# TensorE completion signalling in the shared-expert and routed-expert stages (gate/up, down, transposes)

A Trainium2 kernel in raw Bass, reviewed for correctness before it was run.

## The reference

~~~python
import numpy as np
import jax
import jax.numpy as jnp
def _softmax(x, axis=-1):
    return jax.nn.softmax(x, axis=axis)
def _gelu(x):
    return jax.nn.gelu(x, approximate=True)
def _silu(x):
    return jax.nn.silu(x)
def _sigmoid(x):
    return jax.nn.sigmoid(x)
def _layernorm(x, axis=-1, eps=1e-05):
    m = jnp.mean(x, axis=axis, keepdims=True)
    v = jnp.var(x, axis=axis, keepdims=True)
    return (x - m) / jnp.sqrt(v + eps)
def _scatter_add(tgt, idx, src, axis=0):
    return tgt.at[idx].add(src)
def _segment_sum(src, seg, n):
    return jax.ops.segment_sum(src, seg, n)
kernel_name = 'mk_seq_preln_d1_jaxref_r8_cb44a8'
def setup_inputs(seed: int=0):
    np.random.seed(seed)
    _w = jnp.asarray
    def _L0_attn_setup():
        import jax, jax.numpy as jnp
        import numpy as np
        FEATS = 128
        HEAD = 16
        HEAD_DIM = FEATS // HEAD
        EPS = 1e-12
        def _l2norm(t):
            n = jnp.sqrt(jnp.sum(t * t, axis=-1, keepdims=True))
            return t / jnp.maximum(n, EPS)
        key = jax.random.key(seed)
        ks = jax.random.split(key, 10)
        s = 0.02
        inp = {'x': jax.random.normal(ks[0], (4, 256, FEATS), dtype=jnp.float32), 'Wq': jax.random.normal(ks[1], (FEATS, FEATS), dtype=jnp.float32) * s, 'bq': jnp.zeros((FEATS,), dtype=jnp.float32), 'Wk': jax.random.normal(ks[2], (FEATS, FEATS), dtype=jnp.float32) * s, 'bk': jnp.zeros((FEATS,), dtype=jnp.float32), 'Wv': jax.random.normal(ks[3], (FEATS, FEATS), dtype=jnp.float32) * s, 'bv': jnp.zeros((FEATS,), dtype=jnp.float32), 'Wo': jax.random.normal(ks[4], (FEATS, FEATS), dtype=jnp.float32) * s, 'bo': jnp.zeros((FEATS,), dtype=jnp.float32), 'm': jnp.full((HEAD,), 0.5, dtype=jnp.float32)}
        return inp
    _L0_attn_in = _L0_attn_setup()
    def _L0_ffn_setup():
        import jax, jax.numpy as jnp
        import numpy as np
        B, S, H = (2, 256, 128)
        N, F, SF, K = (16, 128, 512, 1)
        key = jax.random.key(seed)
        ks = jax.random.split(key, 7)
        std = 0.02
        return {'hidden_states': jax.random.normal(ks[0], (B, S, H), dtype=jnp.float32), 'router_w': jax.random.normal(ks[1], (N, H), dtype=jnp.float32) * std, 'gate_up_proj': jax.random.normal(ks[2], (N, H, 2 * F), dtype=jnp.float32) * std, 'down_proj': jax.random.normal(ks[3], (N, F, H), dtype=jnp.float32) * std, 'shared_gate_w': jax.random.normal(ks[4], (SF, H), dtype=jnp.float32) * std, 'shared_up_w': jax.random.normal(ks[5], (SF, H), dtype=jnp.float32) * std, 'shared_down_w': jax.random.normal(ks[6], (H, SF), dtype=jnp.float32) * std}
    _L0_ffn_in = _L0_ffn_setup()
    _d = {'L0_attn_x': _L0_attn_in['x'], 'L0_attn_Wq': _L0_attn_in['Wq'], 'L0_attn_bq': _L0_attn_in['bq'], 'L0_attn_Wk': _L0_attn_in['Wk'], 'L0_attn_bk': _L0_attn_in['bk'], 'L0_attn_Wv': _L0_attn_in['Wv'], 'L0_attn_bv': _L0_attn_in['bv'], 'L0_attn_Wo': _L0_attn_in['Wo'], 'L0_attn_bo': _L0_attn_in['bo'], 'L0_attn_m': _L0_attn_in['m'], 'L0_ffn_router_w': _L0_ffn_in['router_w'], 'L0_ffn_gate_up_proj': _L0_ffn_in['gate_up_proj'], 'L0_ffn_down_proj': _L0_ffn_in['down_proj'], 'L0_ffn_shared_gate_w': _L0_ffn_in['shared_gate_w'], 'L0_ffn_shared_up_w': _L0_ffn_in['shared_up_w'], 'L0_ffn_shared_down_w': _L0_ffn_in['shared_down_w']}
    _x0 = _d['L0_attn_x']
    _d['L0_attn_x'] = jax.random.normal(jax.random.fold_in(jax.random.key(seed), 1), (4, 1024, 128), dtype=_x0.dtype)
    del _x0
    return _d
def reference(L0_attn_x, L0_attn_Wq, L0_attn_bq, L0_attn_Wk, L0_attn_bk, L0_attn_Wv, L0_attn_bv, L0_attn_Wo, L0_attn_bo, L0_attn_m, L0_ffn_router_w, L0_ffn_gate_up_proj, L0_ffn_down_proj, L0_ffn_shared_gate_w, L0_ffn_shared_up_w, L0_ffn_shared_down_w):
    def _L0_attn_ref(x, Wq, bq, Wk, bk, Wv, bv, Wo, bo, m):
        import jax, jax.numpy as jnp
        import numpy as np
        FEATS = 128
        HEAD = 16
        HEAD_DIM = FEATS // HEAD
        EPS = 1e-12
        def _l2norm(t):
            n = jnp.sqrt(jnp.sum(t * t, axis=-1, keepdims=True))
            return t / jnp.maximum(n, EPS)
        b, n, f = x.shape
        def proj(W, bias):
            y = x @ W + bias
            return y.reshape(b, n, HEAD, HEAD_DIM).transpose(0, 2, 1, 3)
        q = _l2norm(proj(Wq, bq))
        k = _l2norm(proj(Wk, bk))
        v = proj(Wv, bv)
        sim = jnp.einsum('bhid,bhjd->bhij', q, k)
        sigma_m = jax.nn.sigmoid(m).reshape(1, HEAD, 1, 1)
        scaling = jnp.asarray(n, dtype=x.dtype) ** sigma_m
        attn = sim / scaling
        out = jnp.einsum('bhij,bhjd->bhid', attn, v)
        out = out.transpose(0, 2, 1, 3).reshape(b, n, f)
        return out @ Wo + bo
    def _L0_ffn_ref(hidden_states, router_w, gate_up_proj, down_proj, shared_gate_w, shared_up_w, shared_down_w):
        import jax, jax.numpy as jnp
        import numpy as np
        B, S, H = (2, 256, 128)
        N, F, SF, K = (16, 128, 512, 1)
        b, s, h = hidden_states.shape
        hidden = hidden_states.reshape(-1, h)
        t = hidden.shape[0]
        logits = hidden @ router_w.T
        top_vals, top_idx = jax.lax.top_k(logits, K)
        scores = jnp.full_like(logits, -jnp.inf)
        scores = scores.at[jnp.arange(t)[:, None], top_idx].set(top_vals)
        scores = jax.nn.sigmoid(scores.astype(jnp.float32)).astype(hidden.dtype)
        routed_in = hidden[None, :, :] * scores.T[:, :, None]
        gate_up = jnp.einsum('nth,nhf->ntf', routed_in, gate_up_proj)
        gate, up = jnp.split(gate_up, 2, axis=-1)
        routed_out = jnp.einsum('ntf,nfh->nth', up * jax.nn.silu(gate), down_proj)
        expert_sum = routed_out.sum(axis=0)
        shared = jax.nn.silu(hidden @ shared_gate_w.T) * (hidden @ shared_up_w.T) @ shared_down_w.T
        return (shared + expert_sum).reshape(b, s, h)
    x = L0_attn_x
    x = x + _L0_attn_ref(_layernorm(x, axis=-1), L0_attn_Wq, L0_attn_bq, L0_attn_Wk, L0_attn_bk, L0_attn_Wv, L0_attn_bv, L0_attn_Wo, L0_attn_bo, L0_attn_m)
    x = x + _L0_ffn_ref(_layernorm(x, axis=-1), L0_ffn_router_w, L0_ffn_gate_up_proj, L0_ffn_down_proj, L0_ffn_shared_gate_w, L0_ffn_shared_up_w, L0_ffn_shared_down_w)
    return x
_drawn_inputs = setup_inputs
def setup_inputs(seed=0):
    import zlib
    import numpy as np
    out = dict(_drawn_inputs(seed))
    spreads = {'L0_attn_bq': (0.0, 0.392),
     'L0_attn_bk': (0.0, 0.1),
     'L0_attn_bv': (0.0, 0.1),
     'L0_attn_bo': (0.0, 0.1),
     'L0_attn_m': (0.5, 0.6)}
    factors = {'L0_ffn_router_w': 8.0,
     'L0_ffn_gate_up_proj': 8.0,
     'L0_ffn_down_proj': 8.0,
     'L0_ffn_shared_gate_w': 4.85,
     'L0_ffn_shared_up_w': 4.812,
     'L0_ffn_shared_down_w': 4.825}
    for name, (base, spread) in spreads.items():
        noise = np.random.default_rng([zlib.crc32(name.encode()), seed]).standard_normal(out[name].shape)
        drawn = base * np.exp(spread * noise) if base else spread * noise
        out[name] = jnp.asarray(drawn.astype(out[name].dtype))
    for name, factor in factors.items():
        out[name] = (out[name] * factor).astype(out[name].dtype)
    return out
~~~

## The kernel before

This version passed the check below.

Parts that the change does not touch are left out, as marked.

~~~python
from contextlib import ExitStack
import numpy as np
import concourse.bass as bass
from concourse import mybir
ALU = mybir.AluOpType
ACT = mybir.ActivationFunctionType
AX = mybir.AxisListType
F32 = mybir.dt.float32
F32R = mybir.dt.float32r
I32 = mybir.dt.int32
P = 128
def build_block(nc, x, Wq, bq, Wk, bk, Wv, bv, Wo, bo, m, router_w, gate_up, down, shared_gate, shared_up,
                shared_down, out):
    B, S, D = x.shape
    HEADS = m.shape[0]
    HD = D // HEADS
    E, _, F2 = gate_up.shape
    F = F2 // 2
    SF = shared_gate.shape[0]
    T = B * S
    NT = T // P
    TB = S // P
    Q = 4
    NQ = NT // Q
    QB = TB // Q
    KC = SF // P
    NG = -(-(NT + E - 1) // Q)
    SLOT_TILES = NG * Q
    SLOTS = SLOT_TILES * P
    QKV = 3 * D
    W = D + 1
    QRING = 2
    RING = 3
    EPS = 1e-5
    EC = 4
    C1 = 5
    ZERO_LOADS = 8
    ZW = SLOT_TILES * W // ZERO_LOADS
    POOL_FINAL = NQ - 4
    POOL_QUADS = 5
    EARLY = NQ - 2
    assert D == P and F == P and QB == 2 and NG == 12 and KC == 4
    x_slots = nc.dram_tensor("x_slots", (SLOTS, W), F32, kind="Internal").ap()
    y_rows = nc.dram_tensor("y_rows", (1 + T + SLOTS, D), F32, kind="Internal").ap()
    x_rows = x.rearrange("b (j p) d -> p (b j) d", p=P)
    out_rows = out.rearrange("b (j p) d -> p (b j) d", p=P)
    with ExitStack() as ctx:
        def sb(name, shape, dt=F32):
            return ctx.enter_context(nc.sbuf_tensor(name, shape, dt))
        def sem(name):
            return ctx.enter_context(nc.semaphore(name))
# ... lines 52 to 61 left out
        w_o = sb("w_o", [P, D])
        ident = sb("ident", [P, P])
        before = sb("before", [P, P])
        ones = sb("ones", [P, P])
# ... lines 66 to 68 left out
        sgT = sb("sgT", [P, 2, SF], F32R)
        suT = sb("suT", [P, 2, SF], F32R)
        sdT = sb("sdT", [P, 2, KC * D], F32R)
        w_gu = sb("w_gu", [P, 2, E, F2], F32R)
        w_dn = sb("w_dn", [P, E, D])
        sg_act = sb("sg_act", [P, 2, 512])
        s_act = sb("s_act", [P, 2, 512])
        s_spl = sb("s_spl", [P, 2, 2, 512], F32R)
        yT = sb("yT", [P, 512])
        top = sb("top", [P, NT])
        score = sb("score", [P, NT])
# ... lines 80 to 93 left out
        PARTS = (slice(0, Q * EARLY), slice(Q * EARLY, NT))
# ... lines 95 to 101 left out
        with ExitStack() as attention:
            def sb_a(name, shape, dt=F32):
                return attention.enter_context(nc.sbuf_tensor(name, shape, dt))
# ... lines 105 to 122 left out
            rw_in = sb_a("rw_in", [E, D])
            sg_in = sb_a("sg_in", [P, KC, D])
            su_in = sb_a("su_in", [P, KC, D])
            sd_in = sb_a("sd_in", [P, SF])
        xgT = sb("xgT", [P, 2, 2, Q * P], F32R)
        e_actT = sb("e_actT", [P, 2, Q * P])
        xg = sb("xg", [P, 2, Q, W])
        eg_act = sb("eg_act", [P, 2, Q, F])
        e_act = sb("e_act", [P, 2, Q, F])
        yg = sb("yg", [P, SLOT_TILES, D])
        home = sb("home", [P, SLOT_TILES], I32)
        away = sb("away", [P, SLOT_TILES])
        past = sb("past", [1, SLOT_TILES, E])
        bank = [ctx.enter_context(nc.psum_tensor(f"bank{i}", [P, 512], F32)) for i in range(4)]
        pair = ctx.enter_context(nc.psum_tensor("quad_banks", [P, 4, 512], F32))
        ps_xT, ps_qy, ps_vk, ps_log = bank
        ps_yT, ps_y = bank[0], bank[1]
        ps_gT, ps_aT, ps_yg = bank[3], bank[1], bank[2]
        setup_bank = bank[3]
        ld_x = [sem(f"ld_x{c}") for c in range(NQ)]
# ... lines 143 to 166 left out
        hs_pool, scat = sem("hs_pool"), sem("scat")
        s_gu_mm, s_silu, s_act_rdy, s_hi, s_spl_rdy, s_dn_mm = (
            sem("s_gu_mm"), sem("s_silu"), sem("s_act_rdy"), sem("s_hi"), sem("s_spl_rdy"), sem("s_dn_mm"))
        yT_sb, yT_mm, y_free = sem("yT_sb"), sem("yT_mm"), sem("y_free")
        xg_ld = [sem("xg_ld0"), sem("xg_ld1")]
        gT_mm, gT_sb, e_gu_mm, e_silu, e_act_rdy = (
            sem("gT_mm"), sem("gT_sb"), sem("e_gu_mm"), sem("e_silu"), sem("e_act_rdy"))
        gT_hi = sem("gT_hi")
        aT_mm, aT_sb, e_dn_mm, yg_rdy = sem("aT_mm"), sem("aT_sb"), sem("e_dn_mm"), sem("yg_rdy")
        away_rdy, home_rdy, back = sem("away_rdy"), sem("home_rdy"), sem("back")
        ld_y = [sem(f"ld_y{c}") for c in range(NQ)]
# ... lines 178 to 182 left out
        STEPS = NQ + 3
        SPLIT_STEPS = (2, 4, 6, 8)
# ... lines 185 to 194 left out
        def slots(dram, g):
            return dram[bass.ds(g * (Q * P), Q * P), :].rearrange("(j p) d -> p j d", p=P)
        def gate_up_banks(par):
            return pair[:, 2 * par:2 * par + 2, :].rearrange("p a (b n) -> p (a b) n", b=2)
        def over_groups(step, eng, filler=lambda k: None):
            step(0, 1, (1, 0))
# ... lines 201 to 213 left out
        def _(sp):
# ... lines 215 to 238 left out
            sp.dma_start(w_dn[:], down.rearrange("e f h -> f e h")).then_inc(ld_wd, 16)
            def load_group(g, par):
                sp.dma_start(xg[:, par], slots(x_slots, g)).then_inc(xg_ld[par], 16)
            def experts(i, par, stages=(3, 2, 1, 0)):
                g = i * 2 + par
                if 0 in stages:
                    if not (isinstance(i, int) and g < 2):
                        sp.wait_ge(gT_mm, g - 1)
                        sp.wait_ge(home_rdy, g - 1)
                    load_group(g, par)
            sp.wait_ge(scat, 16 * NT)
            experts(0, 0, (0,))
# ... lines 251 to 260 left out
        def _(pool):
            g = nc.gpsimd
            g.memset(eps_col[:], EPS)
            g.memset(zero_col[:], 0.0).then_inc(k_col, 1)
            g.memset(ident[:], 0.0)
            g.memset(before[:], 1.0)
            g.memset(ones[:], 1.0)
# ... lines 268 to 271 left out
            pool.wait_ge(z_done, 1)
            g.affine_select(out=ident[:], in_=ident[:], compare_op=ALU.not_equal, fill=1.0, base=0,
                            pattern=[[-1, P]], channel_multiplier=1).then_inc(k_id, 1)
            g.affine_select(out=before[:], in_=before[:], compare_op=ALU.is_gt, fill=0.0, base=0,
# ... lines 276 to 353 left out
        def _(act):
# ... lines 355 to 370 left out
            def norm_h(c):
                act.wait_ge(rstd2, c + 1)
                for t in tiles(c):
                    last = a.activation(h_rows[:, t, 0:D], xres[:, t, :], ACT.Identity, bias=nm2[:, t:t + 1],
                                        scale=rs2[:, t:t + 1])
                last.then_inc(h_rdy, 1)
            def xT_copy(c):
                act.wait_ge(xT_mm, turn_no["x", c])
# ... lines 379 to 411 left out
            def weights_hi(n):
                act.wait_ge(su_mm, n + 1)
                dst = (sgT, suT, sdT, rwT)[n][:, 0]
                a.copy(dst, setup_bank[:, 0:dst.shape[1]]).then_inc(su_cp, 1)
            def take_scores(i):
                act.wait_ge(top_rdy, i + 1)
                a.activation(score[:, PARTS[i]], top[:, PARTS[i]], ACT.Sigmoid).then_inc(score_rdy, 1)
            def silu_shared(c, k):
                n = c * KC + k
                act.wait_ge(s_gu_mm, n + 1)
                a.activation(sg_act[:, k % 2], pair[:, 2 * (k % 2)], ACT.Silu).then_inc(s_silu, 1)
            def hi_shared(c, k):
                act.wait_ge(s_act_rdy, c * KC + k + 1)
                if not (isinstance(c, int) and c == 0 and k < 2):
                    act.wait_ge(s_dn_mm, c * KC + k - 1)
                a.copy(s_spl[:, k % 2, 0], s_act[:, k % 2]).then_inc(s_hi, 1)
            act.wait_ge(wc_mm, 1)
            a.copy(w_c[:], pair[:, 0, 0:QKV]).then_inc(wc_rdy, 1)
            std(rs1, mv1, var1, std1, 0)
            xT_copy(1)
# ... lines 432 to 471 left out
            def yT_copy(c):
                act.wait_ge(s_dn_mm, (c + 1) * KC)
                a.copy(yT[:], ps_yT[:]).then_inc(yT_sb, 1)
            def shared(lo, hi):
                if lo > 0:
                    hi_shared(lo, 0)
                    for k in range(2, KC):
                        silu_shared(lo, k)
                        hi_shared(lo, k - 1)
                for c in range(lo + 1, hi):
                    silu_shared(c, 0)
                    hi_shared(c - 1, KC - 1)
                    silu_shared(c, 1)
                    hi_shared(c, 0)
                    yT_copy(c - 1)
                    for k in range(2, KC):
                        silu_shared(c, k)
                        hi_shared(c, k - 1)
                hi_shared(hi - 1, KC - 1)
                if hi < NQ:
                    experts(0, 0, (0,))
                yT_copy(hi - 1)
            def experts(i, par, stages=(3, 2, 1, 0)):
                g = i * 2 + par
                if 0 in stages:
                    act.wait_ge(gT_mm, g + 1)
                    a.copy(xgT[:, par, 0], ps_gT[:]).then_inc(gT_hi, 1)
                if 1 in stages:
                    act.wait_ge(e_gu_mm, g)
                    a.activation(eg_act[:, (par - 1) % 2], gate_up_banks((par - 1) % 2)[:, :, 0:F],
                                 ACT.Silu).then_inc(e_silu, 1)
                if 3 in stages:
                    act.wait_ge(e_dn_mm, g - 2)
                    a.copy(yg[:, bass.ds((g - 3) * Q, Q), :], ps_yg[:].rearrange("p (j d) -> p j d", d=D)
                           ).then_inc(yg_rdy, 1)
            shared(0, C1)
# ... lines 508 to 513 left out
        def _(dve):
# ... lines 515 to 520 left out
            def stats(c, st, mv, done):
                for t in tiles(c):
                    last = v.bn_stats(st[:, t, :], xres[:, t, :])
                link(last)
                for t in tiles(c):
                    last = v.bn_aggr(mv[:, t, :], st[:, t, :])
                last.then_inc(done, 1)
            def x_stats(c):
                dve.wait_ge(ld_x[c], 16)
# ... lines 530 to 540 left out
            def take_qkv(c):
# ... lines 542 to 547 left out
                for j, t in enumerate(tiles(c)):
                    if j % 2 == 0:
                        dve.wait_ge(qkv_mm, 2 * c + j // 2 + 1)
                    last = v.scalar_tensor_tensor(out=qkv[:, c % QRING, j, :], in0=pair[:, j, 0:QKV],
                                                  scalar=rs1[:, t:t + 1], in1=b_qkv[:], op0=ALU.mult, op1=ALU.add)
                    if j % 2:
                        last.then_inc(qkv_sb, 1)
            def head_sums(c):
                dve.wait_ge(sq_done, c + 1)
# ... lines 557 to 577 left out
            def weights_lo(n):
                dve.wait_ge(su_cp, n + 1)
                w = (sgT, suT, sdT, rwT)[n]
                v.tensor_tensor(w[:, 1], setup_bank[:, 0:w.shape[2]], w[:, 0].bitcast(F32), ALU.subtract
                                ).then_inc(su_lo, 1)
            def act_shared(c, k):
                dve.wait_ge(s_silu, c * KC + k + 1)
                if not (isinstance(c, int) and c == 0 and k < 2):
                    dve.wait_ge(s_spl_rdy, c * KC + k - 1)
                v.tensor_tensor(s_act[:, k % 2], pair[:, 2 * (k % 2) + 1], sg_act[:, k % 2], ALU.mult
                                ).then_inc(s_act_rdy, 1)
            def lo_shared(c, k):
                dve.wait_ge(s_hi, c * KC + k + 1)
                v.tensor_tensor(s_spl[:, k % 2, 1], s_act[:, k % 2], s_spl[:, k % 2, 0].bitcast(F32), ALU.subtract
                                ).then_inc(s_spl_rdy, 1)
            dve.wait_ge(k_id, 1)
            v.tensor_scalar(center[:], ident[:], -1.0 / D, None, ALU.add).then_inc(center_rdy, 1)
            x_stats(0)
            dve.wait_ge(ach, 1)
# ... lines 597 to 630 left out
                dve.wait_ge(log_mm, t.stop // Q)
                v.tensor_reduce(top[:, t], logits[:, t, :], AX.X, ALU.max).then_inc(top_rdy, 1)
                dve.wait_ge(top_rdy, i + 1)
                v.tensor_tensor(key[i], logits[:, t, :], top[:, t].unsqueeze(2).broadcast_to([P, n, E]), ALU.is_equal
                                ).then_inc(log_read, 1)
                dve.wait_ge(log_read, i + 1)
                link(v.tensor_tensor(key[i], key[i], rank_key[:, t, :], ALU.mult))
                link(v.tensor_reduce(ktop[i][:], key[i], AX.X, ALU.max))
                link(v.tensor_tensor(hot[i][:].rearrange("p e t -> p t e"), key[i],
                                     ktop[i][:].unsqueeze(2).broadcast_to([P, n, E]), ALU.is_equal))
                link(v.tensor_reduce(cnt_part[:, i], hot[i][:], AX.X, ALU.add))
            def count_ahead(i):
                link(v.tensor_tensor_scan(run[i][:].rearrange("p e t -> p (e t)"),
                                          run_mask[i][:].rearrange("p e t -> p (e t)"),
                                          hot[i][:].rearrange("p e t -> p (e t)"), 0.0, ALU.mult, ALU.add))
                link(v.tensor_tensor(run[i][:], run[i][:], hot[i][:], ALU.mult))
                link(v.tensor_reduce(ahead[:, PARTS[i]], run[i][:].rearrange("p e t -> p t e"), AX.X, ALU.add))
            def place(i):
                link(v.tensor_tensor(run[i][:], hot[i][:], base[:, i].unsqueeze(2).broadcast_to([P, E, sizes[i]]),
                                     ALU.mult))
                link(v.tensor_reduce(first[:, PARTS[i]], run[i][:].rearrange("p e t -> p t e"), AX.X, ALU.add))
                v.tensor_tensor(pos[:, PARTS[i]], first[:, PARTS[i]], ahead[:, PARTS[i]], ALU.add).then_inc(pos_rdy, 1)
            dve.wait_ge(k_pool, 2)
            choose(0)
            act_shared(0, 0)
            act_shared(0, 1)
            lo_shared(0, 0)
            count_ahead(0)
            lo_shared(0, 1)
            choose(1)
            v.tensor_tensor(cnt[:], cnt_part[:, 0], cnt_part[:, 1], ALU.add).then_inc(cnt_rdy, 1)
            act_shared(0, 2)
            count_ahead(1)
            dve.wait_ge(cnt_mm, 1)
            link(v.tensor_scalar(tot_i[:], ps_vk[:, 32:32 + E], float(P - 1), None, ALU.add))
            link(v.tensor_scalar(til_i[:], tot_i[:], P.bit_length() - 1, None, ALU.logical_shift_right))
            link(v.tensor_copy(til[:], til_i[:]))
            link(v.tensor_tensor_scan(til_end[:], ones[:, 0:E], til[:], 0.0, ALU.mult, ALU.add))
            link(v.tensor_tensor(base[:, 0], til_end[:], til[:], ALU.subtract))
            link(v.tensor_scalar(base[:, 0], base[:, 0], float(P), -1.0, ALU.mult, ALU.add))
            link(v.tensor_tensor(base[:, 0], ps_vk[:, 0:E], base[:, 0], ALU.add))
            link(v.tensor_tensor(base[:, 1], cnt_part[:, 0], base[:, 0], ALU.add))
            place(0)
            place(1)
            lo_shared(0, 2)
            act_shared(0, 3)
            link(v.tensor_tensor(past[:], til_end[0:1, :].unsqueeze(1).broadcast_to([1, SLOT_TILES, E]), tile_no[:],
                                 ALU.is_le))
            link(v.tensor_reduce(eid_f[:], past[:], AX.X, ALU.add))
            by_group = eid_f[:].rearrange("o (g j) -> o g j", j=Q)
            v.tensor_scalar(eid[:, 3:NG + 3, 0], by_group, float(E - 1), float(D), ALU.min, ALU.mult
                            ).then_inc(eid_rdy, 1)
            v.tensor_scalar(eid[:, 1:NG + 1, 1], by_group, float(E - 1), float(D), ALU.min, ALU.mult
                            ).then_inc(eid_rdy, 1)
            def add_experts(c):
                dve.wait_ge(ld_y[c], 16)
                dve.wait_ge(y_free, c + 2)
                r = xres[:, Q * c:Q * c + Q, :]
                v.tensor_tensor(r, r, h_rows[:, Q * c:Q * c + Q, 0:D], ALU.add).then_inc(fin, 1)
            def add_shared(c):
                dve.wait_ge(yT_mm, c + 1)
                r = xres[:, bass.ds(c * Q, Q), :]
                v.tensor_tensor(r, ps_y[:].rearrange("p (j d) -> p j d", d=D), r, ALU.add).then_inc(y_free, 1)
            def shared(lo, hi):
                if lo > 0:
                    lo_shared(lo, 0)
                    for k in range(2, KC):
                        act_shared(lo, k)
                        lo_shared(lo, k - 1)
                for c in range(lo + 1, hi):
                    act_shared(c, 0)
                    lo_shared(c - 1, KC - 1)
                    act_shared(c, 1)
                    lo_shared(c, 0)
                    act_shared(c, 2)
                    lo_shared(c, 1)
                    add_shared(c - 1)
                    act_shared(c, 3)
                    lo_shared(c, 2)
                lo_shared(hi - 1, KC - 1)
                if hi < NQ:
                    dve.wait_ge(k_ids, 2)
                    experts(0, 0, (0,))
                else:
                    for c in range(POOL_FINAL, NQ - 1):
                        add_experts(c)
                add_shared(hi - 1)
            def experts(i, par, stages=(3, 2, 1, 0)):
                g = i * 2 + par
                if 0 in stages:
                    dve.wait_ge(xg_ld[par], (i + 1) * 16)
                    here = bass.ds(g * Q, Q)
                    v.scalar_tensor_tensor(out=away[:, here], in0=xg[:, par, :, D], scalar=0.0, in1=free_row[:, here],
                                           op0=ALU.is_equal, op1=ALU.mult).then_inc(away_rdy, 1)
                    dve.wait_ge(away_rdy, g + 1)
                    v.tensor_tensor(home[:, here], xg[:, par, :, D], away[:, here], ALU.add).then_inc(home_rdy, 1)
                    dve.wait_ge(gT_hi, g + 1)
                    v.tensor_tensor(xgT[:, par, 1], ps_gT[:], xgT[:, par, 0].bitcast(F32), ALU.subtract
                                    ).then_inc(gT_sb, 1)
                if 1 in stages:
                    dve.wait_ge(e_silu, g)
                    v.tensor_tensor(e_act[:, (par - 1) % 2], gate_up_banks((par - 1) % 2)[:, :, F:F2],
                                    eg_act[:, (par - 1) % 2], ALU.mult).then_inc(e_act_rdy, 1)
                if 2 in stages:
                    dve.wait_ge(aT_mm, g - 1)
                    v.tensor_copy(e_actT[:, par], ps_aT[:]).then_inc(aT_sb, 1)
            shared(0, C1)
            over_groups(experts, dve, lambda k: act_shared(C1, k))
            shared(C1, NQ)
            add_experts(NQ - 1)
        @block.tensor
        def _(pe):
            te = nc.tensor
            pe.wait_ge(k_id, 1)
            def center_weights():
                pe.wait_ge(center_rdy, 1)
                pe.wait_ge(ld_wa, 16 * 3)
                te.matmul(pair[:, 0, 0:QKV], center[:], w_qkv[:], start=True, stop=True).then_inc(wc_mm, 1)
            def turn(src, kind, c):
                n = turn_no[kind, c]
                if kind == "x":
                    pe.wait_ge(ld_x[c], 16)
                else:
                    pe.wait_ge(h_rdy, c + 1)
                if n > 1:
                    pe.wait_ge(xT_sb, n - 1)
                for j, t in enumerate(tiles(c)):
                    last = te.transpose(ps_xT[:, P * j:P * j + P], src[:, t, 0:D], ident[:])
                last.then_inc(xT_mm, 1)
            def project(c):
                if c == 0:
                    pe.wait_ge(wc_rdy, 1)
                pe.wait_ge(xT_sb, turn_no["x", c])
                for j in range(Q):
                    if j % 2 == 0 and c >= 1:
                        pe.wait_ge(qkv_sb, 2 * (c - 1) + j // 2 + 1)
                    last = te.matmul(pair[:, j, 0:QKV], xT[:, c % 2, P * j:P * j + P], w_c[:], start=True, stop=True)
                    if j % 2:
                        last.then_inc(qkv_mm, 1)
            def v_by_k(c):
                b, h = divmod(c, QB)
                if h == 0 and b >= 1:
                    pe.wait_ge(wb_rdy, b)
                pe.wait_ge(v_rdy, c + 1)
                for j in range(Q):
                    last = te.matmul(ps_vk[:, 0:D], qkv[:, c % QRING, j, 2 * D:QKV], qkv[:, c % QRING, j, D:2 * D],
                                     start=(h == 0 and j == 0), stop=(h == QB - 1 and j == Q - 1))
                last.then_inc(vk_mm, 1)
            def fold_wo(b):
                if b == 0:
                    pe.wait_ge(ld_wo, 16 * 2)
                pe.wait_ge(vkm_rdy, b + 1)
                te.matmul(ps_vk[:, D:2 * D], vkm[:, b % 2], w_o[:], start=True, stop=True).then_inc(wb_mm, 1)
            def turn_q(c):
                pe.wait_ge(q_rdy, c + 1)
                if c >= 2:
                    pe.wait_ge(x1_rdy, c - 1)
                if c >= 1:
                    pe.wait_ge(qT_sb, c)
                for j in range(Q):
                    last = te.transpose(ps_qy[:, P * j:P * j + P], qkv[:, c % QRING, j, 0:D], ident[:])
                last.then_inc(qT_mm, 1)
            def attend(c):
                pe.wait_ge(qT_sb, min(c + 2, NQ))
                pe.wait_ge(wb_rdy, c // QB + 1)
                if c >= 1:
                    pe.wait_ge(x1_rdy, c)
                for j in range(Q):
                    last = te.matmul(ps_qy[:, P * j:P * j + P], qT[:, c % RING, P * j:P * j + P], wb[:, c // QB % 2],
                                     start=True, stop=True)
                last.then_inc(y_mm, 1)
            def split_product(out, lhs, rhs):
                te.matmul(out, lhs[:, 0], rhs[:, 0], start=True, stop=False)
                te.matmul(out, lhs[:, 0], rhs[:, 1], start=False, stop=False)
                return te.matmul(out, lhs[:, 1], rhs[:, 0], start=False, stop=True)
            def route(c):
                pe.wait_ge(hT_rdy, c + 1)
                if c == EARLY:
                    pe.wait_ge(log_read, 1)
                for t in tiles(c):
                    last = split_product(ps_log[:, E * t:E * t + E], hT[:, :, P * t:P * t + P], rwT)
                last.then_inc(log_mm, 1)
            def turn_weights(n):
                if n == 0:
                    pe.wait_ge(ld_ws, 16 * 4)
                else:
                    pe.wait_ge(su_lo, n)
                if n == 3:
                    last = te.transpose(setup_bank[:, 0:E], rw_in[:], ident[0:E, 0:E])
                else:
                    for k in range(KC):
                        src = (sg_in[:, k, :], su_in[:, k, :], sd_in[:, P * k:P * k + P])[n]
                        last = te.transpose(setup_bank[:, P * k:P * k + P], src, ident[:])
                last.then_inc(su_mm, 1)
            def gate_up_shared(c, k):
                n = c * KC + k
                if not (isinstance(c, int) and n < 2):
                    pe.wait_ge(s_act_rdy, n - 1)
                h = hT[:, :, bass.ds(c * 512, 512)]
                split_product(pair[:, 2 * (k % 2)], sgT[:, :, P * k:P * k + P], h)
                split_product(pair[:, 2 * (k % 2) + 1], suT[:, :, P * k:P * k + P], h).then_inc(s_gu_mm, 1)
            def down_shared(c, k):
                pe.wait_ge(s_spl_rdy, c * KC + k + 1)
                if k == 0 and not (isinstance(c, int) and c == 0):
                    pe.wait_ge(yT_sb, c)
                w, h = sdT[:, :, D * k:D * k + D], s_spl[:, k % 2]
                te.matmul(ps_yT[:], w[:, 0], h[:, 0], start=(k == 0), stop=False)
                te.matmul(ps_yT[:], w[:, 1], h[:, 0], start=False, stop=False)
                te.matmul(ps_yT[:], w[:, 0], h[:, 1], start=False, stop=(k == KC - 1)).then_inc(s_dn_mm, 1)
            turn(xres, "x", 0)
            turn(xres, "x", 1)
            center_weights()
            for s in range(STEPS):
                if live(s):
                    project(s)
                for c in attended(s):
                    attend(c)
                    if c == NQ - 2:
                        turn(h_rows, "h", c - 1)
                if s == NQ + 1:
                    pe.wait_ge(qkv_sb, 2 * NQ)
                    gate_up_shared(0, 0)
                else:
                    for c in turned(s):
                        turn(h_rows, "h", c)
                    if s == NQ + 2:
                        gate_up_shared(0, 1)
                if live(s - 1):
                    v_by_k(s - 1)
                    turn_q(s - 1)
                if s >= 1 and live(s + 1):
                    turn(xres, "x", s + 1)
                if s < 4:
                    turn_weights(s)
                if s == NQ:
                    fold_wo(NQ // QB - 1)
                for c in turned(s):
                    if c == 0:
                        pe.wait_ge(su_lo, 4)
                    route(c)
                if live(s) and s >= 1 and (s - 1) % 2:
                    fold_wo((s - 1) // 2)
            gate_up_shared(0, 2)
            down_shared(0, 0)
            pe.wait_ge(cnt_rdy, 1)
            te.matmul(ps_vk[:, 0:E], before[:], cnt[:], start=True, stop=True)
            te.matmul(ps_vk[:, 32:32 + E], ones[:], cnt[:], start=True, stop=True).then_inc(cnt_mm, 1)
            gate_up_shared(0, 3)
            down_shared(0, 1)
            def turn_y(c, first=False):
                pe.wait_ge(yT_sb, c + 1)
                pe.wait_ge(y_free, c + 1)
                for j in range(Q):
                    last = te.transpose(ps_y[:, P * j:P * j + P], yT[:, P * j:P * j + P], ident[:])
                last.then_inc(yT_mm, 1)
            def shared(lo, hi):
                if lo > 0:
                    for k in range(2, KC):
                        gate_up_shared(lo, k)
                        down_shared(lo, k - 2)
                for c in range(lo + 1, hi):
                    gate_up_shared(c, 0)
                    down_shared(c - 1, KC - 2)
                    gate_up_shared(c, 1)
                    down_shared(c - 1, KC - 1)
                    gate_up_shared(c, 2)
                    turn_y(c - 1)
                    down_shared(c, 0)
                    gate_up_shared(c, 3)
                    down_shared(c, 1)
                if hi < NQ:
                    experts(0, 0, (0,))
                down_shared(hi - 1, KC - 2)
                down_shared(hi - 1, KC - 1)
                turn_y(hi - 1)
            def columns(g, which):
                _, vals = nc.values_load_multi_w_load_instructions(
                    eid_flat[0:1, bass.ds((g * 2 + which) * Q, Q)], engines=(mybir.EngineType.PE,), min_val=0,
                    max_val=(E - 1) * D,
                    skip_runtime_bounds_check_because="VectorE made them as D * min(a count of experts, E - 1)")
                return vals
            eid_flat = eid[:].rearrange("o g s j -> o (g s j)")
            gu_cols = w_gu[:].rearrange("p s e c -> p s (e c)")
            dn_cols = w_dn[:].rearrange("p e c -> p (e c)")
            def experts(i, par, stages=(3, 2, 1, 0)):
                g = i * 2 + par
                if 0 in stages:
                    pe.wait_ge(xg_ld[par], (i + 1) * 16)
                    if not (isinstance(g, int) and g == 0):
                        pe.wait_ge(gT_sb, g)
                    for j in range(Q):
                        mm = te.transpose(ps_gT[:, P * j:P * j + P], xg[:, par, j, 0:D], ident[:])
                    mm.then_inc(gT_mm, 1)
                if 1 in stages:
                    cols = columns(g, 1)
                    pe.wait_ge(gT_sb, g)
                    for j in range(Q):
                        mm = split_product(gate_up_banks((par - 1) % 2)[:, j, :],
                                           xgT[:, (par - 1) % 2, :, P * j:P * j + P],
                                           gu_cols[:, :, bass.ds(cols[j] * 2, F2)])
                    mm.then_inc(e_gu_mm, 1)
                if 3 in stages:
                    cols = columns(g, 0)
                    pe.wait_ge(aT_sb, g - 2)
                    if not (isinstance(g, int) and g == 3):
                        pe.wait_ge(yg_rdy, g - 3)
                    for j in range(Q):
                        mm = te.matmul(ps_yg[:, P * j:P * j + P], e_actT[:, (par - 3) % 2, P * j:P * j + P],
                                       dn_cols[:, bass.ds(cols[j], D)], start=True, stop=True)
                    mm.then_inc(e_dn_mm, 1)
                if 2 in stages:
                    pe.wait_ge(e_act_rdy, g - 1)
                    if not (isinstance(g, int) and g == 2):
                        pe.wait_ge(aT_sb, g - 2)
                    for j in range(Q):
                        mm = te.transpose(ps_aT[:, P * j:P * j + P], e_act[:, par, j, :], ident[:])
                    mm.then_inc(aT_mm, 1)
            shared(0, C1)
            pe.wait_ge(eid_rdy, 2)
            pe.wait_ge(we_lo, E // EC)
            pe.wait_ge(ld_wd, 16)
            over_groups(experts, pe, lambda k: gate_up_shared(C1, k))
            shared(C1, NQ)
_INS = ["L0_attn_x", "L0_attn_Wq", "L0_attn_bq", "L0_attn_Wk", "L0_attn_bk", "L0_attn_Wv", "L0_attn_bv", "L0_attn_Wo",
        "L0_attn_bo", "L0_attn_m", "L0_ffn_router_w", "L0_ffn_gate_up_proj", "L0_ffn_down_proj",
        "L0_ffn_shared_gate_w", "L0_ffn_shared_up_w", "L0_ffn_shared_down_w"]
def kernel(**inputs):
    import concourse.bacc as bacc
    from concourse.bass_utils import run_bass_kernel_spmd
    nc = bacc.Bacc("TRN2", target_bir_lowering=False, num_devices=1)
    arrays = {name: np.ascontiguousarray(inputs[name]) for name in _INS}
    args = [nc.dram_tensor(name, a.shape, F32, kind="ExternalInput").ap() for name, a in arrays.items()]
    out = nc.dram_tensor("out", arrays["L0_attn_x"].shape, F32, kind="ExternalOutput").ap()
    build_block(nc, *args, out)
    return run_bass_kernel_spmd(nc, [arrays], core_ids=[0]).results[0]["out"]
~~~

## The change

In the shared-expert and routed-expert stages, TensorE now signals the other engines from a drain that follows each batch of matmuls or transposes, instead of from the last matmul of the batch. Each semaphore keeps its name, its increment of 1 and its place in the program. A consumer of `s_gu_mm`, `s_dn_mm`, `yT_mm`, `gT_mm`, `e_gu_mm`, `aT_mm` or `e_dn_mm` therefore sees the count rise only once the whole batch has left the array. The attention stages keep their signals on the last matmul.

~~~diff
--- before.py
+++ after.py
@@ -827,17 +827,19 @@
                 if not (isinstance(c, int) and n < 2):
                     pe.wait_ge(s_act_rdy, n - 1)
                 h = hT[:, :, bass.ds(c * 512, 512)]
                 split_product(pair[:, 2 * (k % 2)], sgT[:, :, P * k:P * k + P], h)
-                split_product(pair[:, 2 * (k % 2) + 1], suT[:, :, P * k:P * k + P], h).then_inc(s_gu_mm, 1)
+                split_product(pair[:, 2 * (k % 2) + 1], suT[:, :, P * k:P * k + P], h)
+                pe.drain().then_inc(s_gu_mm, 1)
             def down_shared(c, k):
                 pe.wait_ge(s_spl_rdy, c * KC + k + 1)
                 if k == 0 and not (isinstance(c, int) and c == 0):
                     pe.wait_ge(yT_sb, c)
                 w, h = sdT[:, :, D * k:D * k + D], s_spl[:, k % 2]
                 te.matmul(ps_yT[:], w[:, 0], h[:, 0], start=(k == 0), stop=False)
                 te.matmul(ps_yT[:], w[:, 1], h[:, 0], start=False, stop=False)
-                te.matmul(ps_yT[:], w[:, 0], h[:, 1], start=False, stop=(k == KC - 1)).then_inc(s_dn_mm, 1)
+                te.matmul(ps_yT[:], w[:, 0], h[:, 1], start=False, stop=(k == KC - 1))
+                pe.drain().then_inc(s_dn_mm, 1)
             turn(xres, "x", 0)
             turn(xres, "x", 1)
             center_weights()
             for s in range(STEPS):
@@ -880,10 +882,10 @@
             def turn_y(c, first=False):
                 pe.wait_ge(yT_sb, c + 1)
                 pe.wait_ge(y_free, c + 1)
                 for j in range(Q):
-                    last = te.transpose(ps_y[:, P * j:P * j + P], yT[:, P * j:P * j + P], ident[:])
-                last.then_inc(yT_mm, 1)
+                    te.transpose(ps_y[:, P * j:P * j + P], yT[:, P * j:P * j + P], ident[:])
+                pe.drain().then_inc(yT_mm, 1)
             def shared(lo, hi):
                 if lo > 0:
                     for k in range(2, KC):
                         gate_up_shared(lo, k)
@@ -918,34 +920,34 @@
                     pe.wait_ge(xg_ld[par], (i + 1) * 16)
                     if not (isinstance(g, int) and g == 0):
                         pe.wait_ge(gT_sb, g)
                     for j in range(Q):
-                        mm = te.transpose(ps_gT[:, P * j:P * j + P], xg[:, par, j, 0:D], ident[:])
-                    mm.then_inc(gT_mm, 1)
+                        te.transpose(ps_gT[:, P * j:P * j + P], xg[:, par, j, 0:D], ident[:])
+                    pe.drain().then_inc(gT_mm, 1)
                 if 1 in stages:
                     cols = columns(g, 1)
                     pe.wait_ge(gT_sb, g)
                     for j in range(Q):
-                        mm = split_product(gate_up_banks((par - 1) % 2)[:, j, :],
+                        split_product(gate_up_banks((par - 1) % 2)[:, j, :],
                                            xgT[:, (par - 1) % 2, :, P * j:P * j + P],
                                            gu_cols[:, :, bass.ds(cols[j] * 2, F2)])
-                    mm.then_inc(e_gu_mm, 1)
+                    pe.drain().then_inc(e_gu_mm, 1)
                 if 3 in stages:
                     cols = columns(g, 0)
                     pe.wait_ge(aT_sb, g - 2)
                     if not (isinstance(g, int) and g == 3):
                         pe.wait_ge(yg_rdy, g - 3)
                     for j in range(Q):
-                        mm = te.matmul(ps_yg[:, P * j:P * j + P], e_actT[:, (par - 3) % 2, P * j:P * j + P],
+                        te.matmul(ps_yg[:, P * j:P * j + P], e_actT[:, (par - 3) % 2, P * j:P * j + P],
                                        dn_cols[:, bass.ds(cols[j], D)], start=True, stop=True)
-                    mm.then_inc(e_dn_mm, 1)
+                    pe.drain().then_inc(e_dn_mm, 1)
                 if 2 in stages:
                     pe.wait_ge(e_act_rdy, g - 1)
                     if not (isinstance(g, int) and g == 2):
                         pe.wait_ge(aT_sb, g - 2)
                     for j in range(Q):
-                        mm = te.transpose(ps_aT[:, P * j:P * j + P], e_act[:, par, j, :], ident[:])
-                    mm.then_inc(aT_mm, 1)
+                        te.transpose(ps_aT[:, P * j:P * j + P], e_act[:, par, j, :], ident[:])
+                    pe.drain().then_inc(aT_mm, 1)
             shared(0, C1)
             pe.wait_ge(eid_rdy, 2)
             pe.wait_ge(we_lo, E // EC)
             pe.wait_ge(ld_wd, 16)
~~~

## The check

The check is the build for the chip, then a run in the instruction-level simulator with its race detector on. The run must end, and the outputs must be finite and agree with the reference within bounds. The ways it can end:

A. it passes
B. a data race: two accesses to the same memory (SBUF, PSUM or DRAM) that nothing orders, a PSUM bank conflict among them
C. a semaphore race: a wait that different increments can meet, or an increment or clear that is not ordered with a wait and can change what the wait sees
D. deadlock or hang: instructions wait on each other for ever, whether the build finds the cycle, the simulator stops, or the run times out
E. NaN or inf turns up in an output or on the way
F. wrong values: finite, but they differ from the reference by more than the check allows
G. a read of memory that was never written or still holds another tile's data, or an access out of bounds
H. the build refuses the kernel: no space, an operand or instruction that the hardware rules do not allow, or a check of the builder such as low-precision accumulation
I. the chip stops the program with an error

## The review, before the run

The arithmetic, operands, PSUM banks and `start`/`stop` flags are the same on both sides. What moves is the instruction that carries seven semaphore increments.

**Does a drain's increment imply completion?** This is the main risk. An increment on a trailing nop would be unsafe, because the sequencer can run it while a matmul is still in flight. The Trainium skill's PSUM page says that a standalone signal belongs on a drain, which waits until the engine is idle. `pe.drain().then_inc(s_gu_mm, 1)` has that form. It covers PSUM writes and also operand reads, so buffer releases hold:
- `xg` is reloaded after `sp.wait_ge(gT_mm, g - 1)`.
- `s_spl` is rewritten after `act.wait_ge(s_dn_mm, c * KC + k - 1)`.

**Placement.** Every drain comes after the last matmul of its batch and outside the `for j` loop, so there is one increment per batch. In `gate_up_shared` it follows both products, so both banks `2 * (k % 2)` and `2 * (k % 2) + 1` are covered. No later line uses the removed `last` or `mm`.

**Counts**, with NT=32, NQ=8, KC=4, NG=12, C1=5:
- `s_gu_mm`: 4 calls for c=0, 16 in `shared(0, C1)`, 2 fillers, and 2+8 in `shared(C1, NQ)`. That is 32, and the last wait is 7*4+3+1 = 32.
- `s_dn_mm`: 2 before the shared stage, 18 in the first span and 12 in the second, again 32. `yT_copy(7)` waits for 32.
- `yT_mm`: `turn_y` runs for c=0..7, so 8. `add_shared(7)` waits for 8.
- `gT_mm`, `e_gu_mm`, `aT_mm`, `e_dn_mm`: one each per group. Stage 0 waits for g+1, stage 1 for g, stage 2 for g-1 and stage 3 for g-2. These match groups g, g-1, g-2 and g-3.

**Semaphore races.** In the code shown, each of the seven semaphores is raised only by TensorE, in program order, and TensorE waits on none of them. No wait gains a second source.

**Deadlock.** A drain depends only on TensorE work already issued, and the waits of that work precede it in the same stream. For example, `pe.wait_ge(s_spl_rdy, ...)` stands before the three down matmuls and their drain. No wait moved across an increment, so no new cycle arises. The drain also works inside `over_groups`, since it has no operand that depends on the trip.

**PSUM reuse.**
- Between consecutive shared chunks, `gate_up_shared` rewrites the `pair` banks after `s_act_rdy >= n-1`, which VectorE raises after reading the odd bank and after waiting for `s_silu`, which ScalarE raises after reading the even bank.
- `ps_yT` (bank 0) is restarted after `yT_sb >= c`.
- `ps_y` (bank 1) is rewritten after `y_free >= c+1`.
- `ps_aT` shares bank 1. Its first write waits for `e_act_rdy`, which VectorE raises after `add_shared(4)` has read the bank.
- `ps_yg` waits for `yg_rdy`, and `ps_gT` for `gT_sb`.
- None of these lines changed, and the drains only delay the handover to the reader.

**Accumulation groups.** `down_shared` accumulates over four k in bank 0, with gate/up work in other banks between. A drain does not write PSUM or touch the written-bits. `start=(k == 0)` still opens the group, and `stop` still falls on the last product.

**Dynamic columns.** `cols[j]` is loaded before the matmuls that use it. The drain comes afterwards and does not interfere with the registers.

**Build.** `pe` is a block engine handle of the kind on which `sp.dma_start` is called, so a drain method on it is expected. A drain has no operands to violate a rule. SBUF and PSUM allocation is unchanged.

**Numerics and unwritten reads.** These are identical to the earlier version, which passed. The extra idle time costs speed only.

The least trusted place is how the race detector models the drain. If it did not join the drain with earlier matmuls, ScalarE's Silu read of `pair` after `s_gu_mm` would be reported first. The earlier code already relied on one increment on the last matmul covering the whole batch. A drain in the same queue is at least as strong.

Chances: A 91%, B 3%, C 1%, D 2%, E 0.3%, F 0.7%, G 0.5%, H 1%, I 0.5%.

Forecast: A.

## The result

The version passed the check. It also gave the right result on a Trainium2 chip.

## Which parts matter

Each of these was run through the same check:

- the change without its part at lines 831 to 831 (from `split_product(pair[:, 2 * (k % 2) + 1], suT[:, :, P * k:P * k + P], h)`) of the kernel before: passed the check
- the change without its part at lines 839 to 839 (from `te.matmul(ps_yT[:], w[:, 0], h[:, 1], start=False, stop=(k == KC - 1))`) of the kernel before: passed the check
- the change without its part at lines 938 to 947 (from `mm = te.matmul(ps_yg[:, P * j:P * j + P], e_actT[:, (par - 3) % 2, P *`) of the kernel before: passed the check

## Why

The change alters which TensorE instruction carries seven increments. Before, it was the last matmul or transpose of a batch. Now it is a drain directly behind that batch. Both forms signal completion: the Trainium skill's PSUM page says that an update attached to an engine instruction fires when it completes, that matmuls complete in program order, and that a drain waits until the engine is idle.

**Handing PSUM to readers.** In `gate_up_shared`, `pe.drain().then_inc(s_gu_mm, 1)` stands after both products. ScalarE reads `pair[:, 2 * (k % 2)]` after `act.wait_ge(s_gu_mm, n + 1)`. VectorE reads the odd bank only after `s_silu`, which follows that wait. Had the drain stood between the two products, VectorE's read could have met the second product still being written (not run).

**Releases that no wait names directly.** At the overwrite itself, some buffers stand behind a count from a later batch, and that count also covers earlier TensorE work:
- `yT`: `yT_copy(c)` waits only for `s_dn_mm` to reach (c+1)\*4. The transposes of `turn_y(c-1)`, which read the old `yT`, stand earlier in TensorE's stream than `down_shared(c, 0)`, so that count covers them.
- `xgT`: ScalarE overwrites the half of group g-2 after `gT_mm` reaches g+1. TensorE's products over group g-2 ran at trip g-1, before trip g's transposes.
- `e_act`: VectorE overwrites group g-3's half after `e_silu` reaches g, which follows `e_gu_mm` reaching g. TensorE's transposes of group g-3 ran at trip g-1.
- `e_actT`: VectorE overwrites group g-4's half after `aT_mm` reaches g-1. TensorE's down matmuls for group g-4 ran at trip g-1.

A drain covers all of these, since nothing issued earlier may still be running when it fires. A trailing nop would lose them, because its increment can fire while matmuls are in flight (not run).

**Counts.** Each drain stands outside `for j in range(Q)`, so a batch still gives 1. `s_gu_mm` gets 4+16+2+10 = 32, where the 2 from the fillers is inferred from `for k in range(2, KC)` in the second span. `s_dn_mm` gets 2+18+12 = 32. The last waits ask for 32. A drain inside the loop would add 4 per group; `act.wait_ge(gT_mm, g + 1)` would open for group 0 after one of its four transposes, and for later groups it could open before their first (not run).

**Deadlock.** A drain waits only for TensorE work already issued, and every wait of that work stands before it in the same stream. No wait moved, so no new cycle exists.

**Numbers.** Operands, banks and the `start`/`stop` flags are the same.

**What the runs decide.** The version before, the full change, and three partial forms all passed. The partial forms restore the matmul-carried signal for `s_gu_mm`, for `s_dn_mm`, and for `e_dn_mm` with `aT_mm`. So under this check the two forms are interchangeable at those places, and mixing them in one stream is accepted. Since the version before passed, no drain was needed for correctness under this check.

**What is not settled.** The `yT_mm`, `gT_mm` and `e_gu_mm` parts were not left out one by one. No timing is shown. How the race detector represents a drain is known only through the passes.

## On a chip

Little is left open, since the version also gave the right result on a Trainium2 chip. That a drain's increment is a true completion signal on the hardware, unlike a nop's, rests on the Trainium skill's PSUM page; how many chip runs or input draws stand behind the result is not shown, nor is the time the drains cost.

## The review in hindsight

The forecast was right. The deciding step was the first: it set a drain apart from a trailing nop and applied that to operand reads as well as PSUM writes ("so buffer releases hold"). The counts for `s_gu_mm` and `s_dn_mm` close another route to a fault.

One part was thinner than it looked. For releases of operand buffers it named only `xg` and `s_spl`, where a wait names the consuming batch directly. `yT`, `xgT`, `e_act` and `e_actT` are overwritten once a different, later batch has been counted, as in `act.wait_ge(s_dn_mm, (c + 1) * KC)` guarding `yT`. A weaker signal could have failed at those places too. The general remark that the drain is "at least as strong" as the old signal does cover them, so the conclusion stands.

The doubt over how the race detector models the drain was fairly placed and fairly small; the passes closed it for this kernel.

## What to carry to other kernels

When an increment moves from an engine instruction to a standalone one, first ask whether the new carrier waits for completion: a drain does, a nop does not. Then check that it stands after the last instruction of the batch, at the same loop depth as the old increment, so that the count per trip stays the same. Finally list the buffers released by a later batch's count, because the new signal must cover the earlier work of that engine on which those releases rely, and not only its own batch.
